# A change to a kernel

A Trainium2 kernel in raw Bass. Each change is traced through the code before it is run; then its result is given, and at the end why.

## The inputs

From the reference program:

~~~python
kernel_name = 'mk_gnn_resnorm_d4_gnn_r8_04a2d6'
~~~

The reference program's inputs, by name, type and shape:

~~~text
x: float32 [6250, 128]
src: int32 [206250]
dst: int32 [206250]
edge_attr_32: float32 [206250, 32]
edge_weight: float32 [206250]
L0_gnn_W1: float32 [128, 128]
L0_gnn_b1: float32 [128]
L0_gnn_W2: float32 [128, 128]
L0_gnn_b2: float32 [128]
L0_gnn_W3: float32 [128, 128]
L0_gnn_b3: float32 [128]
L1_gnn_Wq: float32 [128, 128]
L1_gnn_bq: float32 [128]
L1_gnn_Wk: float32 [128, 128]
L1_gnn_bk: float32 [128]
L1_gnn_Wv: float32 [128, 128]
L1_gnn_bv: float32 [128]
L1_gnn_We: float32 [32, 128]
L1_gnn_Wskip: float32 [128, 128]
L1_gnn_bskip: float32 [128]
L1_gnn_W1: float32 [128, 128]
L1_gnn_b1: float32 [128]
L1_gnn_W2: float32 [128, 128]
L1_gnn_b2: float32 [128]
L2_gnn_W_msg: float32 [128, 128]
L2_gnn_W_upd: float32 [128, 256]
L2_gnn_b_upd: float32 [128]
L3_gnn_W: float32 [128, 128]
L3_gnn_b: float32 [128]
~~~

## The kernel

This version passes the check below. Parts that the changes do not touch are left out, as marked.

~~~python
from contextlib import ExitStack
import concourse.bass as bass
from concourse import mybir
F32 = mybir.dt.float32
BF16 = mybir.dt.bfloat16
I32 = mybir.dt.int32
I16 = mybir.dt.int16
ALU = mybir.AluOpType
ACT = mybir.ActivationFunctionType
AX = mybir.AxisListType
P = 128
N_NODES = 6250
N_EDGES = 206250
WN = -(-N_NODES // P)
SLOTS = 16
HALF = SLOTS // 2
TILES = -(-(-(-N_EDGES // P)) // SLOTS) * SLOTS
ITERS = TILES // SLOTS
SUP = 4
GROUPS = TILES // SUP
# ... lines 21 to 26 stand in the diff
HC = 32
KV = 2 * P
YW = 2 * P + HEADS
GRP = 7
NG = WN // GRP
# ... lines 32 to 35 left out
LINEARS = ["conv1", "conv2", "conv3", "q", "qe", "k", "v", "attr_out", "skip", "mlp1", "mlp2",
           "msg", "upd_agg", "upd_h", "hyp"]
LIN = {n: i for i, n in enumerate(LINEARS)}
WEIGHTS = ["conv1", "conv2", "conv3", "q", "k", "v", "skip", "mlp1", "mlp2", "msg", "upd_agg", "upd_h", "hyp"]
BIASES = ["conv1", "conv2", "conv3", "q", "k", "v", "skip", "mlp1", "mlp2", "upd", "hyp"]
WI = {n: i for i, n in enumerate(WEIGHTS + ["qe", "attr_out"])}
# ... lines 42 to 45 left out
def build(nc, x_in, src_pt, dst_pt, dst_ext, wgt_pt, attr_pt, weights, we, we_t, biases, out):
    def dram(name, shape, dt):
        return nc.dram_tensor(name, shape, dt).ap()
    table = [dram(f"table{k}", (NPAD, P), F32) for k in range(5)]
    kv_table = dram("kv_table", (NPAD, KV), F32)
    v_edges = dram("v_edges", (P, TILES, P), F32)
    alpha_rows = dram("alpha_rows", (HEADS, EPAD), F32)
# ... lines 53 to 58 stand in the diff
        def sb(name, shape, dt):
            return ctx.enter_context(nc.sbuf_tensor(name, shape, dt))
        def sem(name):
            return ctx.enter_context(nc.semaphore(name))
        X = sb("X", [P, WN, P], F32)
        U0 = sb("U0", [P, TILES * HEADS], F32)
        U = U0[:, 0:WN * P].rearrange("p (w f) -> p w f", f=P)
        alpha = U0[:, :].rearrange("p (t h) -> p t h", h=HEADS)
        BIG = sb("BIG", [P, 19072], F32)
        B1 = BIG[:, 0:WN * P].rearrange("p (w f) -> p w f", f=P)
        B2 = BIG[:, WN * P:2 * WN * P].rearrange("p (w f) -> p w f", f=P)
# ... lines 70 to 83 stand in the diff
        sc_s = BIG[:, 0:HEADS * TILES].rearrange("p (h j) -> p h j", h=HEADS)
        sc_m = BIG[:, 6656:6656 + HEADS * TILES].rearrange("p (h j) -> p h j", h=HEADS)
        reset_f = BIG[:, 13120:13120 + TILES]
        reset_b = BIG[:, 13120 + TILES:13120 + 2 * TILES]
        d_cur = BIG[:, 13120 + 2 * TILES:13120 + 3 * TILES].bitcast(I32)
        sc_w = X
        iota_n = sb("iota_n", [P, NPAD], I16)
        src_i = sb("src_i", [P, TILES], I32)
        dst_f = sb("dst_f", [P, TILES], F32)
# ... lines 93 to 99 left out
        XT = work[:, GRP * P:2 * GRP * P].rearrange("p (g f) -> p g f", f=P)
        tmp7 = work[:, 2 * GRP * P:3 * GRP * P].rearrange("p (g f) -> p g f", f=P)
# ... lines 102 to 107 left out
        D = sb("D", [P, SUP, P], F32)
        a16 = sb("a16", [P, SUP * HEADS], F32)
        W = sb("W", [P, len(WI), P], F32)
        Bv = sb("Bv", [P, len(BI), P], F32)
        zeros = sb("zeros", [1, 512], F32)
        ones = sb("ones", [P, 1], F32)
        ident = sb("ident", [P, P], F32)
        thr = sb("thr", [P, 1], F32)
        thr_i = sb("thr_i", [P, 1], I32)
        negp = sb("negp", [P, WN], F32)
# ... lines 118 to 123 stand in the diff
        inorm = sb("inorm", [P, WN], F32)
        st = [sb(f"st{i}", [P, WN], F32) for i in range(6)]
        den = sb("den", [P, WN, HEADS], F32)
        fin8 = sb("fin8", [P, 16], F32)
        rowc = sb("rowc", [4, 4, 132], F32)
        cin = sb("cin", [P, 8], F32)
# ... lines 130 to 136 stand in the diff
        s_const = sem("s_const")
        s_dve = sem("s_dve")
        s_ask = sem("s_ask")
# ... lines 140 to 147 stand in the diff
        l_copied = sem("l_copied")
        l_product = sem("l_product")
        l_evac = sem("l_evac")
        l_split = sem("l_split")
        s_table = sem("s_table")
        s_slot = [sem(f"s_slot{j}") for j in range(SLOTS)]
        s_idx = sem("s_idx")
        PASSES = ["agg0", "agg1", "agg2", "agg3", "agg4"]
        p_tile = {k: sem("tile_ready_" + k) for k in PASSES + ["attA", "attC"]}
        p_hot = {k: [sem(f"hot_ready{j}_" + k) for j in range(SUP)] for k in PASSES + ["attC"]}
        p_used = {k: [sem(f"hot_used{j}_" + k) for j in range(SUP)] for k in PASSES + ["attC"]}
# ... lines 159 to 179 left out
        s_gate = sem("s_gate")
        block = ctx.enter_context(nc.Block())
        def tf_range(eng, w):
            t0 = eng.value_load(tf[0:1, bass.ds(w, 1)], min_val=0, max_val=GROUPS - 1)
            t1 = eng.value_load(tf[0:1, bass.ds(w + 1, 1)], min_val=0, max_val=GROUPS - 1)
# ... lines 185 to 188 left out
        def _(sp):
            n = [0]
            def load(dst, src):
                sp.dma_start(dst, src).then_inc(s_load, 16)
                n[0] += 16
# ... lines 194 to 200 stand in the diff
            for h in range(HEADS):
                r = slice(h * HC, (h + 1) * HC)
                sp.wait_ge(s_const, 1)
                load(W[r, WI["qe"], r], we_t[r, :])
# ... lines 205 to 208 left out
            sp.wait_ge(s_tf, 1)
            sp.dma_start(tf_dram, tf_ci[0:64, :]).then_inc(s_tables, 16)
            sp.wait_ge(s_tables, 16)
# ... lines 212 to 217 stand in the diff
                sp.dma_start(dst, U).then_inc(s_table, 16)
            def relay(k):
                base = gathered[0]
                with sp.Fori(0, ITERS) as i:
                    landed = sp.snap(i * 16 + (16 + base))
                    for j in range(SLOTS):
                        sp.wait_ge(s_slot[j], landed)
# ... lines 225 to 233 stand in the diff
            for h in range(2):
                sp.dma_start(primer[h], tf_ci[0:64, :]).then_inc(a_save[h], 16)
            base = gathered[0]
            gathered[0] += 16 * ITERS
            with sp.Fori(0, ITERS) as i:
                landed = sp.snap(i * 16 + (16 + base))
                loaded = sp.snap(i * 16 + 16)
                for h in range(2):
                    done = sp.value_load(group_done[0:1, bass.ds(i * RING + (h * 2 + 1), 1)],
                                         min_val=1, max_val=STEPS + 1)
                    sp.wait_ge(a_step, done)
                    sp.sem_inc(s_gate, 1)
# ... lines 246 to 256 left out
                    sp.sem_inc(p_tile["attA"], HALF // SUP)
# ... lines 258 to 277 left out
            for h in range(2):
                sp.wait_ge(a_save[h], (ITERS + 1) * 16)
            sp.dma_start(wgt, wgt_pt).then_inc(s_wgt, 16)
            with sp.Fori(0, ITERS) as i:
                loaded = sp.snap(i * 16 + 16)
                for h in range(2):
                    done = sp.value_load(group_done[0:1, bass.ds(i * RING + (h * 2 + 1), 1)],
                                         min_val=1, max_val=STEPS + 1)
                    sp.wait_ge(p_used["attC"][SUP - 1], done + 1)
                    sp.sem_inc(s_gate, 1)
                    hs = slice(h * HALF, (h + 1) * HALF)
                    sp.dma_start(ring2[:, hs, :], attr_pt[:, bass.ds(i * SLOTS + h * HALF, HALF), :]).then_inc(c_attr[h], 16)
                    sp.dma_start(G1[:, hs, :], v_edges[:, bass.ds(i * SLOTS + h * HALF, HALF), :]).then_inc(c_v[h], 16)
# ... lines 291 to 298 stand in the diff
            full = N_NODES // P
            rest = N_NODES - full * P
            sp.dma_start(out[0:full * P, :].rearrange("(w p) f -> p w f", p=P), X[:, 0:full, :]).then_inc(s_out, 16)
            sp.dma_start(out[full * P:N_NODES, :], X[0:rest, full, :]).then_inc(s_out, 16)
            sp.wait_ge(s_out, 32)
        @block.gpsimd
        def _(pool):
            g = nc.gpsimd
            g.memset(W[:, WI["qe"]:WI["attr_out"] + 1, :], 0.0).then_inc(s_const, 1)
            g.memset(zeros[:, :], 0.0).then_inc(s_const, 1)
            g.memset(ones[:, :], 1.0).then_inc(s_const, 1)
            g.memset(ident[:, :], 0.0).then_inc(s_const, 1)
            g.iota(iota_n[:, :], [[1, NPAD]], base=0, channel_multiplier=0).then_inc(s_const, 1)
            g.iota(thr_i[:, :], [[0, 1]], base=0, channel_multiplier=P).then_inc(s_const, 1)
# ... lines 313 to 319 stand in the diff
            pool.wait_ge(s_tf, 3)
            gathered = [0]
            def gathers(k, tab, width, writes):
                base = gathered[0]
                gathered[0] += 16 * ITERS
                pool.wait_ge(s_table, 16 * writes)
                ring = G1 if width == P else G2
                calls = base // 16 * 2
                with pool.Fori(0, ITERS) as i:
                    for h in range(2):
                        done = pool.value_load(group_done[0:1, bass.ds(i * RING + (h * 2 + 1), 1)],
                                               min_val=1, max_val=STEPS + 1)
                        pool.wait_ge(a_step if k == "attA" else p_used[k][SUP - 1], done)
                        pool.sem_inc(s_gate, 1)
                        if width == KV:
                            pool.wait_ge(a_save[h], i * 16 + 16)
                            pool.sem_inc(s_gate, 1)
                        g.tensor_copy(idx[:, h * HALF:(h + 1) * HALF],
                                      src_i[:, bass.ds(i * SLOTS + h * HALF, HALF)]).then_inc(s_idx, 1)
                        pool.wait_ge(s_idx, i * 2 + (h + 1 + calls))
                        pool.sem_inc(s_gate, 1)
                        for j in range(h * HALF, (h + 1) * HALF):
# ... lines 342 to 351 stand in the diff
                    s = te + w
                    pool.wait_ge(p_tile["attC"], te + 1)
                    pool.wait_ge(p_used["attC"][SUP - 1], s + 1)
                    pool.sem_inc(s_gate, 1)
                    eb = U0[:, bass.ds(te * (SUP * HEADS), SUP * HEADS)].rearrange("p (t h) -> p t h", h=HEADS)
                    at = ring2[:, :, :].rearrange("p a b -> p (a b)")[:, bass.ds((te % RING) * (SUP * HC), SUP * HC)]
                    yv = Y[:, bass.ds((s % 2) * (SUP * YW), SUP * YW)].rearrange("p (t f) -> p t f", f=YW)
                    for h in range(HEADS):
                        last = g.tensor_tensor(yv[:, :, P + h * HC:P + (h + 1) * HC],
# ... lines 361 to 379 stand in the diff
            def linear(name, wname=None):
                b = NG * lins[0]
                assert LIN[name] == lins[0]
                lins[0] += 1
                with pe.Fori(0, NG) as i:
                    pe.wait_ge(l_staged, i + (b + 1))
                    pe.wait_ge(l_copied, i + (b + 1))
                    for j in range(GRP):
                        last = t.transpose(psT[:, j * P:(j + 1) * P], stage[:, j, :], ident[:, :])
                    last.then_inc(l_transposed, 1)
                    pe.wait_ge(l_copied, i + (b + 2))
                    pe.wait_ge(l_evac, i + (b + 1))
                    for j in range(GRP):
                        last = t.matmul(psO[:, j * P:(j + 1) * P], XT[:, j, :], W[:, WI[wname or name], :],
                                        start=True, stop=True)
                    last.then_inc(l_product, 1)
            def windows(k, width, rhs, degree=False):
                with pe.Fori(0, WN) as w:
                    t0, t1 = tf_range(pe, w)
                    pe.wait_ge(p_bank[k], w + 1)
                    wide = width + 1 if degree else width
                    at = (w % 2) * 512
                    t.matmul(psA[:, bass.ds(at, wide)], zeros[0:1, 0:P], zeros[0:1, 0:wide], start=True, stop=False)
                    with pe.Fori(t0, t1 + 1) as tt:
                        s = tt + w
                        n_step = pe.snap(s + 1)
                        pe.wait_ge(p_tile[k], tt + 1)
                        if k == "attC":
                            pe.wait_ge(c_y, n_step)
                            pe.wait_ge(c_ya, n_step)
                        for j in range(SUP):
                            pe.wait_ge(p_hot[k][j], n_step)
                            if degree:
                                t.matmul(psA[:, bass.ds(at + width, 1)], D[:, j, :], ones[:, :], start=False, stop=False)
                            last = t.matmul(psA[:, bass.ds(at, width)], D[:, j, :], rhs(tt, s, j), start=False, stop=False)
                            last.then_inc(p_used[k][j], 1)
                    t.matmul(psA[:, bass.ds(at, wide)], zeros[0:1, 0:P], zeros[0:1, 0:wide], start=False, stop=True
# ... lines 417 to 426 stand in the diff
            linear("v")
            with pe.Fori(0, WN) as w:
                t0, t1 = tf_range(pe, w)
                qp = BIG[:, 0:WN * 384].bitcast(BF16)
                with pe.Fori(t0, t1 + 1) as tt:
# ... lines 432 to 434 left out
                    for j in range(SUP):
                        for k in range(3):
                            last = t.matmul(psA[:, bass.ds((s % 2) * 1024 + j * 256, 2 * P)],
# ... lines 438 to 449 left out
            for d in range(2):
# ... lines 451 to 454 left out
                t.transpose(psH[:, 2 * P:2 * P + 4], rowc[:, 2 + d, d:P + d], ident[0:4, 0:4]).then_inc(t_tr, 1)
            for b in range(TBLK):
# ... lines 457 to 461 left out
                for h in range(HEADS):
                    last = t.transpose(psT[:, (b % 2) * 512 + h * P:(b % 2) * 512 + h * P + nt],
                                       rows_t[0:nt, b, h, :], ident[0:nt, 0:nt])
                last.then_inc(t_tr, 1)
# ... lines 466 to 472 stand in the diff
            windows("agg4", P, ring_rhs)
        @block.scalar
        def _(act):
# ... lines 476 to 481 left out
            lins = [0]
            act.sem_inc(l_copied, 1)
            def linear():
                b = NG * lins[0]
                lins[0] += 1
                with act.Fori(0, NG) as i:
                    act.wait_ge(l_transposed, i + (b + 2))
                    act.wait_ge(l_product, i + (b + 1))
                    a.activation(XT[:, :, :], grp(psT), ACT.Copy).then_inc(l_copied, 1)
            def evacuate(k, width, dst, extra=None):
                act.sem_inc(p_bank[k], 2)
                with act.Fori(0, WN) as w:
                    act.wait_ge(p_win[k], w + 1)
                    if extra is not None:
# ... lines 496 to 509 stand in the diff
            with act.Fori(0, WN) as w:
                t0, t1 = tf_range(act, w)
                with act.Fori(t0, t1 + 1) as tt:
                    s = tt + w
                    act.wait_ge(p_tile["attA"], tt + 1)
                    act.wait_ge(a_qx, s + 1)
                    act.wait_ge(a_hot, s + 1)
                    a.activation(DTa[:, :], drow.rearrange("p a b -> p (a b)")[:, bass.ds((tt % RING) * (SUP * P), SUP * P)],
                                 ACT.Abs, bias=negp[:, bass.ds(w, 1)]).then_inc(a_abs, 1)
# ... lines 519 to 527 left out
            for b in range(TBLK):
                nt = min(P, TILES - b * P)
                act.wait_ge(t_tr, TBLK + 4 + b + 1)
                a.activation(alpha[:, b * P:b * P + nt, :].rearrange("p t h -> p h t"),
                             psT[:, (b % 2) * 512:(b % 2) * 512 + 512].rearrange("p (h c) -> p h c", h=HEADS)[:, :, 0:nt],
                             ACT.Copy).then_inc(t_cp, 1)
            evacuate("attC", YW, BIG)
            linear()
            linear()
            linear()
            on_ask(B1, B1, ACT.Tanh)
            linear()
# ... lines 540 to 546 stand in the diff
            on_ask(st[0][:, :], st[0][:, :], ACT.Sqrt)
            on_ask(st[2][:, :], st[2][:, :], ACT.Ln)
            linear()
            evacuate("agg4", P, U0)
# ... lines 551 to 554 left out
        def _(dve):
            v = nc.vector
            n = [0]
            def c(ins):
                n[0] += 1
                ins.then_inc(s_dve, 1)
                dve.wait_ge(s_dve, n[0])
            asks = [0]
            def ask(ins):
                asks[0] += 1
                ins.then_inc(s_ask, 1)
                if asks[0] < ASKS:
                    dve.wait_ge(s_reply, asks[0])
# ... lines 568 to 581 stand in the diff
            c(v.tensor_scalar(tmp_i[0:1, 0:GROUPS], tmp_i[0:1, 0:GROUPS], WN - 1, None, ALU.min))
            c(v.tensor_tensor(group_done[:, RING:], tmp_i[0:1, 0:GROUPS], iota_t, ALU.add))
# ... lines 584 to 601 stand in the diff
            dve.sem_inc(l_evac, 1)
            def linear(src, dst, bias=None, split=None):
                b = NG * lins[0]
                lins[0] += 1
                def put(i):
                    v.tensor_copy(stage[:, :, :], src[:, bass.ds(i * GRP, GRP), :]).then_inc(l_staged, 1)
                def take(i, k):
# ... lines 609 to 615 stand in the diff
                        else:
                            v.tensor_tensor(d, o, bb, ALU.add).then_inc(l_evac, 1)
                        return
                    if bias is None:
                        v.tensor_copy(tmp7[:, :, :], o).then_inc(l_split, 1)
                    else:
                        v.tensor_tensor(tmp7[:, :, :], o, bb, ALU.add).then_inc(l_split, 1)
                    base = split[1]
                    kk = base + k * 6 if isinstance(k, int) else k * 6 + base
                    dve.wait_ge(l_split, kk + 1)
                    if dst is not None and split[2]:
# ... lines 627 to 642 stand in the diff
                put(0)
                with dve.Fori(0, NG - 1) as i:
                    dve.wait_ge(l_transposed, i + (b + 2))
                    put(i + 1)
                    take(i, i)
                take(NG - 1, NG - 1)
                dve.wait_ge(l_evac, b + NG + 1)
            def seed(k):
                for j in range(SUP):
                    dve.sem_inc(p_used[k][j], 1)
            def one_hots(k, weighted=False):
                seed(k)
                with dve.Fori(0, WN) as w:
                    t0, t1 = tf_range(dve, w)
                    with dve.Fori(t0, t1 + 1) as tt:
                        s = tt + w
                        n_step = dve.snap(s + 1)
                        i0 = iota_n[:, bass.ds(w * P, P)]
                        for j in range(SUP):
                            dve.wait_ge(p_used[k][j], n_step)
                            at = bass.ds(tt * SUP + j, 1)
                            if weighted:
                                v.tensor_scalar(D[:, j, :], i0, dst_f[:, at], wgt[:, at],
                                                ALU.is_equal, ALU.mult).then_inc(p_hot[k][j], 1)
                            else:
                                v.tensor_scalar(D[:, j, :], i0, dst_f[:, at], None, ALU.is_equal).then_inc(p_hot[k][j], 1)
                dve.wait_ge(p_bank[k], WN + 2)
            def tt(o, x0, x1, op):
                c(v.tensor_tensor(o, x0, x1, op))
            def layernorm(y):
# ... lines 673 to 677 left out
                c(v.tensor_reduce(st[0][:, :], y, AX.X, ALU.add))
                ask(v.tensor_scalar(st[0][:, :], st[0][:, :], 1.0 / P, LN_EPS, ALU.mult, ALU.add))
                c(v.reciprocal(st[1][:, :], st[0][:, :]))
# ... lines 681 to 690 stand in the diff
                tt(U, U, bc(inorm[:, :], full), ALU.mult)
                tt(U, U, bias_full(f"conv{k + 1}"), ALU.add)
                if k < 2:
# ... lines 694 to 705 stand in the diff
            dve.sem_inc(a_hot, 1)
            dve.sem_inc(a_step, 1)
            with dve.Fori(0, WN) as w:
                t0, t1 = tf_range(dve, w)
                with dve.Fori(t0, t1 + 1) as te:
                    s = te + w
                    dve.wait_ge(p_tile["attA"], te + 1)
# ... lines 713 to 716 left out
                    at = ring2[:, :, :].rearrange("p a b -> p (a b)")[:, bass.ds((te % RING) * (SUP * HC), SUP * HC)]
# ... lines 718 to 794 left out
            for k in (1, 2):
# ... lines 796 to 798 left out
                c(v.tensor_scalar(B1, B1, 0.7978845608028654, None, ALU.mult))
                ask(v.tensor_tensor(B1, B1, B3, ALU.mult))
                c(v.tensor_scalar(B1, B1, 0.5, 0.5, ALU.mult, ALU.add))
# ... lines 802 to 809 stand in the diff
            c(v.tensor_scalar(U, U, 0.0, None, ALU.max))
            layernorm(U)
            tt(B1, X[:, :, :], X[:, :, :], ALU.mult)
# ... lines 813 to 856 left out
    extra = EPAD - N_EDGES
    dst = pad(a["dst"], extra, NO_NODE)
# ... lines 859 to 887 left out
~~~

## The check

Each version is built for the chip and then run in the instruction-level simulator with its race detector on. The run must end, and the outputs must be finite and agree with the reference within bounds. A version can fail by a data race, a semaphore race, a deadlock, NaN or inf, wrong values, a read of memory that it has not written, or a refusal by the build. The simulator fills memory that was never written with NaN and refuses most reads of bytes that still belong to an earlier tile.

## Change 1, to the kernel above

~~~diff
--- before.py
+++ after.py
@@ -21,6 +21,15 @@
 RING = SLOTS // SUP
 STEPS = GROUPS + WN - 1
 NPAD = WN * P
+BW = 16
+BN = NPAD // BW
+BCOL = BW * WN
+BHALF = BCOL // 2
+BSUP = 2
+BGROUPS = TILES // BSUP
+BSTEPS = BGROUPS + BN - 1
+BPB = P // BW
+HP = 3 * P + 2
 EPAD = TILES * P
 NO_NODE = 8191
 HEADS = 4
@@ -53,6 +62,8 @@
     ex_rows = dram("ex_rows", (HEADS, EPAD), F32)
     tf_dram = dram("tf_dram", (64, 1), I32)
     primer = dram("primer", (2, 64, 1), I32)
+    btf_dram = dram("btf_dram", (4 * P, 1), I32)
+    adj = dram("adj", (WN, P, NPAD), BF16)
     dst16 = dram("dst16", (1, EPAD), I16)
     ctx = ExitStack()
     with ctx:
@@ -70,14 +81,18 @@
         B3 = BIG[:, WN * YW:WN * YW + WN * P].rearrange("p (w f) -> p w f", f=P)
         qparts = BIG[:, 0:WN * 384].bitcast(BF16).rearrange("p (w k f) -> p w k f", k=3, f=2 * P)
         agg_y = BIG[:, 0:WN * YW].rearrange("p (w f) -> p w f", f=YW)
-        src_lo = BIG[:, 0:TILES]
-        src_hi = BIG[:, TILES:2 * TILES]
-        lo_hot = BIG[:, 4096:4096 + SLOTS * 64].bitcast(BF16).rearrange("p (s c) -> p s c", c=P)
-        hi_hot = BIG[:, 5120:5120 + SLOTS * 32].bitcast(BF16).rearrange("p (s c) -> p s c", c=64)
-        dq_i = BIG[:, 5888:5888 + TILES].bitcast(I32)
-        dlast_i = BIG[0:64, 8192:8192 + TILES].bitcast(I32)
-        dlast_f = BIG[0:64, 10240:10240 + TILES]
-        iota_t = BIG[0:1, 16384 + 1024:16384 + 1024 + GROUPS].bitcast(I32)
+        cols = BIG[:, 0:3 * TILES].rearrange("p (t k) -> p t k", k=3)
+        pair_hot = BIG[:, 4848:4848 + BSUP * BCOL // 2].bitcast(BF16).rearrange("p (j c) -> p j c", c=BCOL)
+        lo_hot = BIG[:, 5632:5632 + BSUP * 64].bitcast(BF16).rearrange("p (j c) -> p j c", c=P)
+        deg_hot = BIG[:, 5760:5760 + BSUP * 32].bitcast(BF16).rearrange("p (j c) -> p j c", c=64)
+        wtab = BIG[:, 5824:5824 + 2 * BN].rearrange("p (w k) -> p w k", k=2)
+        wtab_i = BIG[:, 6624:6624 + 2 * BN].bitcast(I32)
+        dq_i = BIG[:, 17424:17424 + TILES].bitcast(I32)
+        dlast_i = BIG[:, 8192:8192 + TILES].bitcast(I32)
+        dlast_f = BIG[:, 10240:10240 + TILES]
+        ADJ = BIG[:, 12800:12800 + NPAD].bitcast(BF16)
+        Hp = BIG[:, 0:WN * HP // 2].bitcast(BF16).rearrange("p (w f) -> p w f", f=HP)
+        iota_t = BIG[0:1, 7424:7424 + GROUPS].bitcast(I32)
         tmp_i = BIG[:, 12288:12288 + TILES].bitcast(I32)
         tmp_i2 = BIG[:, 14336:14336 + TILES].bitcast(I32)
         rows_t = BIG[:, 0:TBLK * 512].rearrange("p (b h c) -> p b h c", h=HEADS, c=P)
@@ -118,6 +133,13 @@
         negp_i = sb("negp_i", [P, WN], I32)
         tf_cnt = sb("tf_cnt", [P, 1], F32)
         tf_ci = sb("tf_ci", [P, 1], I32)
+        btf_cnt = sb("btf_cnt", [P, 8], F32)
+        btf_ci = sb("btf_ci", [P, 4], I32)
+        btf = sb("btf", [1, 4 * P], I32)
+        colt = sb("colt", [P, BSUP, 3], F32)
+        wof = sb("wof", [P, 2], F32)
+        pair_f32 = BIG[:, 4848:4848 + BGROUPS]
+        zeros_b = sb("zeros_b", [1, BHALF], BF16)
         tf = sb("tf", [1, 64], I32)
         group_done = sb("group_done", [1, RING + GROUPS], I32)
         onorm = sb("onorm", [P, WN], F32)
@@ -130,7 +152,7 @@
         psA = ctx.enter_context(nc.psum_tensor("psA", [P, 2048], F32))
         psT = ctx.enter_context(nc.psum_tensor("psT", [P, 1024], F32))
         psO = ctx.enter_context(nc.psum_tensor("psO", [P, 1024], F32))
-        psH = psA[:, 0:512]
+        psH = psO[:, 0:512]
         def grp(ps):
             return ps[:, 0:GRP * P].rearrange("p (g f) -> p g f", f=P)
         s_load = sem("s_load")
@@ -140,8 +162,18 @@
         s_reply = sem("s_reply")
         s_tf = sem("s_tf")
         s_tables = sem("s_tables")
-        s_hot = sem("s_hot")
-        s_hist = sem("s_hist")
+        b_hot = [sem(f"b_hot{j}") for j in range(BSUP)]
+        b_used = [sem(f"b_used{j}") for j in range(BSUP)]
+        b_win = sem("b_win")
+        b_bank = sem("b_bank")
+        b_block = sem("b_block")
+        b_stored = [sem(f"b_stored{j}") for j in range(2)]
+        b_deg = sem("b_deg")
+        b_wof = sem("b_wof")
+        b_colt = sem("b_colt")
+        d_block = [sem(f"d_block{j}") for j in range(2)]
+        d_read = [sem(f"d_read{j}") for j in range(2)]
+        d_sum = [sem(f"d_sum{j}") for j in range(2)]
         s_misc = sem("s_misc")
         l_staged = sem("l_staged")
         l_transposed = sem("l_transposed")
@@ -194,7 +226,7 @@
             load(src_i[:, :], src_pt)
             load(dst_f[:, :].bitcast(I32), dst_pt)
             load(dq_i, dst_ext[1:1 + EPAD].rearrange("(q j) -> q j", q=P))
-            load(dlast_i, dst_pt[P - 1:P, :].partition_broadcast(64).rearrange("a b c -> a (b c)"))
+            load(dlast_i, dst_pt[P - 1:P, :].partition_broadcast(P).rearrange("a b c -> a (b c)"))
             load(X[:, :, :], x_in.rearrange("(w p) f -> p w f", p=P))
             for k, wt in enumerate(weights):
                 load(W[:, k, :], wt)
@@ -212,6 +244,40 @@
             sp.dma_start(tf[0:1, :], tf_dram.rearrange("a b -> b a")).then_inc(s_tables, 16)
             sp.wait_ge(s_tf, 2)
             sp.dma_start(dst16.rearrange("a (q j) -> (a q) j", q=P), BIG[:, 16384:16384 + TILES // 2].bitcast(I16)).then_inc(s_tables, 16)
+            sp.wait_ge(s_tf, 3)
+            for k in range(4):
+                sp.dma_start(btf_dram[k * P:(k + 1) * P, :], btf_ci[:, k:k + 1]).then_inc(s_tables, 16)
+            sp.wait_ge(s_tables, 112)
+            sp.dma_start(btf[0:1, :], btf_dram.rearrange("a b -> b a")).then_inc(s_tables, 16)
+            for par in range(2):
+                sp.dma_start(primer[par], tf_ci[0:64, :]).then_inc(b_stored[par], 16)
+            with sp.Fori(0, WN // 2) as i:
+                for par in range(2):
+                    sp.wait_ge(b_block, i * 2 + (par + 1))
+                    sp.sem_inc(s_gate, 1)
+                    sp.dma_start(adj[bass.ds(i * 2 + par, 1), :, :].rearrange("a p n -> (a p) n"),
+                                 ADJ[:, par * NPAD:(par + 1) * NPAD]).then_inc(b_stored[par], 16)
+            sp.wait_ge(b_block, WN)
+            sp.dma_start(adj[WN - 1], ADJ[:, 0:NPAD]).then_inc(b_stored[0], 16)
+            sp.wait_ge(b_stored[0], ((WN + 1) // 2 + 1) * 16)
+            sp.wait_ge(b_stored[1], (WN // 2 + 1) * 16)
+            dense = [0]
+            def blocks_in():
+                n = dense[0]
+                dense[0] += 1
+                even, odd = (WN + 1) // 2, WN // 2
+                for par in range(2):
+                    if n:
+                        sp.wait_ge(d_read[par], n * (odd if par else even))
+                    sp.dma_start(ADJ[:, par * NPAD:(par + 1) * NPAD], adj[par]).then_inc(d_block[par], 16)
+                with sp.Fori(1, odd) as i:
+                    for par in range(2):
+                        sp.wait_ge(d_read[par], i + n * (odd if par else even))
+                        sp.sem_inc(s_gate, 1)
+                        sp.dma_start(ADJ[:, par * NPAD:(par + 1) * NPAD],
+                                     adj[bass.ds(i * 2 + par, 1), :, :].rearrange("a p n -> (a p) n")).then_inc(d_block[par], 16)
+                sp.wait_ge(d_read[0], odd + n * even)
+                sp.dma_start(ADJ[:, 0:NPAD], adj[WN - 1]).then_inc(d_block[0], 16)
             gathered = [0]
             def table_write(lin, dst):
                 sp.wait_ge(l_evac, NG * (LIN[lin] + 1) + 1)
@@ -225,9 +291,8 @@
                         if j % SUP == SUP - 1:
                             sp.sem_inc(p_tile[k], 1)
                 gathered[0] += 16 * ITERS
-            for k, lin in enumerate(["conv1", "conv2", "conv3"]):
-                table_write(lin, table[k].rearrange("(w p) f -> p w f", p=P))
-                relay(f"agg{k}")
+            for _ in range(3):
+                blocks_in()
             kvw = kv_table.rearrange("(w p) f -> p w f", p=P)
             table_write("k", kvw[:, :, 0:P])
             table_write("v", kvw[:, :, P:KV])
@@ -291,8 +356,8 @@
                     sp.wait_ge(c_attr[h], loaded)
                     sp.wait_ge(c_v[h], loaded)
                     sp.sem_inc(p_tile["attC"], HALF // SUP)
-            table_write("msg", table[3].rearrange("(w p) f -> p w f", p=P))
-            relay("agg3")
+            sp.wait_ge(l_evac, NG * (LIN["msg"] + 1) + 1)
+            blocks_in()
             table_write("hyp", table[4].rearrange("(w p) f -> p w f", p=P))
             relay("agg4")
             sp.wait_ge(s_ask, ASKS)
@@ -313,7 +378,10 @@
             g.iota(negp_i[:, :], [[-P, WN]], base=0, channel_multiplier=-1).then_inc(s_const, 1)
             g.iota(iota_t, [[1, GROUPS]], base=2, channel_multiplier=0).then_inc(s_const, 1)
             g.memset(group_done[:, 0:RING], 1).then_inc(s_const, 1)
-            pool.wait_ge(s_const, 9)
+            g.memset(zeros_b[:, :], 0.0).then_inc(s_const, 1)
+            g.iota(wtab_i[:, 0:BN], [[BCOL, BN]], base=0, channel_multiplier=0).then_inc(s_const, 1)
+            g.iota(wtab_i[:, BN:2 * BN], [[64, BN]], base=0, channel_multiplier=0).then_inc(s_const, 1)
+            pool.wait_ge(s_const, 12)
             g.affine_select(out=ident[:, :], in_=ident[:, :], compare_op=ALU.not_equal, fill=1.0,
                             base=0, pattern=[[-1, P]], channel_multiplier=1).then_inc(s_const, 1)
             pool.wait_ge(s_load, LOADS * 16)
@@ -342,10 +410,7 @@
                             g.indirect_dma_start(out=ring[:, j, :], out_offset=None, in_=tab,
                                                  in_offset=bass.IndirectOffsetOnAxis(ap=idx[:, j:j + 1], axis=0)
                                                  ).then_inc(s_slot[j], 16)
-            gathers("agg0", table[0], P, 1)
-            gathers("agg1", table[1], P, 2)
-            gathers("agg2", table[2], P, 3)
-            gathers("attA", kv_table, KV, 5)
+            gathers("attA", kv_table, KV, 2)
             with pool.Fori(0, WN) as w:
                 t0, t1 = tf_range(pool, w)
                 with pool.Fori(t0, t1 + 1) as te:
@@ -361,19 +426,49 @@
                                                at.rearrange("p (t c) -> p t c", c=HC),
                                                eb[:, :, h:h + 1].to_broadcast([P, SUP, HC]), ALU.mult)
                     last.then_inc(c_ya, 1)
-            gathers("agg3", table[3], P, 6)
-            gathers("agg4", table[4], P, 7)
+            gathers("agg4", table[4], P, 3)
         @block.tensor
         def _(pe):
             t = nc.tensor
-            pe.wait_ge(s_const, 10)
+            pe.wait_ge(s_const, 13)
             pe.wait_ge(s_load, LOADS * 16)
-            t.matmul(psH[:, 0:64], zeros[0:1, 0:P], zeros[0:1, 0:64], start=True, stop=False)
-            with pe.Fori(0, ITERS) as i:
-                for j in range(SLOTS):
-                    pe.wait_ge(s_hot, i * (2 * SLOTS) + 2 * (j + 1))
-                    t.matmul(psH[:, 0:WN], lo_hot[:, j, :], hi_hot[:, j, 0:WN], start=False, stop=False).then_inc(s_hist, 1)
-            t.matmul(psH[:, 0:64], zeros[0:1, 0:P], zeros[0:1, 0:64], start=False, stop=True).then_inc(s_hist, 1)
+            pe.wait_ge(s_tables, 128)
+            t.matmul(psH[:, 0:64], zeros_b[0:1, 0:P], zeros_b[0:1, 0:64], start=True, stop=False)
+            with pe.Fori(0, BN) as w:
+                t0 = pe.value_load(btf[0:1, bass.ds(w, 1)], min_val=0, max_val=BGROUPS - 1)
+                t1 = pe.value_load(btf[0:1, bass.ds(w + 1, 1)], min_val=0, max_val=BGROUPS - 1)
+                pe.wait_ge(b_bank, w + 1)
+                at = [bass.ds((w % 2) * 1024 + q * 512, BHALF) for q in range(2)]
+                for q in range(2):
+                    t.matmul(psA[:, at[q]], zeros_b[0:1, 0:P], zeros_b[0:1, 0:BHALF], start=True, stop=False)
+                with pe.Fori(t0, t1 + 1) as tt:
+                    n_step = pe.snap(tt + w + 1)
+                    for j in range(BSUP):
+                        pe.wait_ge(b_hot[j], n_step + 1 if j == BSUP - 1 else n_step)
+                        for q in range(2):
+                            t.matmul(psA[:, at[q]], lo_hot[:, j, :], pair_hot[:, j, q * BHALF:(q + 1) * BHALF], start=False, stop=False)
+                        t.matmul(psH[:, 0:64], lo_hot[:, j, :], deg_hot[:, j, :], start=False, stop=False).then_inc(b_used[j], 1)
+                for q in range(2):
+                    last = t.matmul(psA[:, bass.ds((w % 2) * 1024 + q * 512, 2)], zeros_b[0:1, 0:P], zeros_b[0:1, 0:2], start=False, stop=True)
+                last.then_inc(b_win, 1)
+            t.matmul(psH[:, 0:64], zeros_b[0:1, 0:P], zeros_b[0:1, 0:64], start=False, stop=True).then_inc(b_deg, 1)
+            dense = [0]
+            def adjacency_product(k):
+                n = dense[0]
+                dense[0] += 1
+                even, odd = (WN + 1) // 2, WN // 2
+                wide = 3 * P + (1 if k == 0 else 0)
+                def block_of(par, i, base, first):
+                    pe.wait_ge(d_block[par], i * 16 + (base + 1) * 16)
+                    pe.wait_ge(d_sum[par], i + (base + 1))
+                    for c in range(WN):
+                        last = t.matmul(psA[:, par * 512:par * 512 + wide], ADJ[:, par * NPAD + c * P:par * NPAD + (c + 1) * P],
+                                        Hp[:, c, 0:wide], start=(c == 0), stop=(c == WN - 1))
+                    last.then_inc(d_read[par], 1)
+                with pe.Fori(0, odd) as i:
+                    block_of(0, i, n * even, False)
+                    block_of(1, i, n * odd, False)
+                block_of(0, odd, n * even, False)
             lins = [0]
             pe.sem_inc(l_transposed, 1)
             pe.sem_inc(l_product, 1)
@@ -417,10 +512,9 @@
                              ).then_inc(p_win[k], 1)
             def ring_rhs(tt, s, j):
                 return G[:, bass.ds((tt % RING) * (SUP * P) + j * P, P)]
-            pe.wait_ge(s_tables, 48)
             for k, name in enumerate(["conv1", "conv2", "conv3"]):
                 linear(name)
-                windows(f"agg{k}", P, ring_rhs, degree=(k == 0))
+                adjacency_product(k)
             linear("q")
             linear("qe")
             linear("k")
@@ -466,7 +560,7 @@
             windows("attC", YW, lambda tt, s, j: Y[:, bass.ds((s % 2) * (SUP * YW) + j * YW, YW)])
             for name in ["attr_out", "skip", "mlp1", "mlp2", "msg"]:
                 linear(name)
-            windows("agg3", P, ring_rhs)
+            adjacency_product(3)
             linear("upd_agg")
             linear("upd_h")
             linear("hyp")
@@ -496,14 +590,28 @@
                         a.activation(extra[:, bass.ds(w, 1)], psA[:, bass.ds((w % 2) * 512 + width, 1)], ACT.Copy)
                     a.activation(dst[:, bass.ds(w * width, width)], psA[:, bass.ds((w % 2) * 512, width)], ACT.Copy
                                  ).then_inc(p_bank[k], 1)
+            act.wait_ge(s_tables, 128)
+            act.sem_inc(b_bank, 2)
+            def block_out(par, i):
+                act.wait_ge(b_stored[par], i * 16 + 16)
+                done = i * 2 * BPB + par * BPB
+                blk = ADJ[:, par * NPAD:(par + 1) * NPAD].rearrange("p (h d) -> p h d", d=P)
+                for k in range(BPB):
+                    act.wait_ge(b_win, done + (k + 1))
+                    ps = psA[:, (k % 2) * 1024:(k % 2) * 1024 + 1024].rearrange("p (q c) -> p q c", q=2)[:, :, 0:BHALF]
+                    a.activation(blk[:, :, k * BW:(k + 1) * BW].rearrange("p h (q d) -> p h q d", q=2),
+                                 ps.rearrange("p q (d h) -> p h q d", h=WN), ACT.Copy).then_inc(b_bank, 1)
+                act.wait_ge(b_bank, done + (BPB + 2))
+                act.sem_inc(b_block, 1)
+            with act.Fori(0, WN // 2) as i:
+                for par in range(2):
+                    block_out(par, i)
+            block_out(0, WN // 2)
             on_ask(st[0][:, :], st[0][:, :], ACT.Sqrt)
             linear()
-            evacuate("agg0", P, U0, extra=inorm)
             on_ask(st[0][:, :], st[0][:, :], ACT.Sqrt)
             linear()
-            evacuate("agg1", P, U0)
             linear()
-            evacuate("agg2", P, U0)
             on_ask(st[0][:, :], st[0][:, :], ACT.Sqrt)
             for _ in range(4):
                 linear()
@@ -540,7 +648,6 @@
             on_ask(B1, B1, ACT.Tanh)
             on_ask(st[0][:, :], st[0][:, :], ACT.Sqrt)
             linear()
-            evacuate("agg3", P, U0)
             linear()
             linear()
             on_ask(st[0][:, :], st[0][:, :], ACT.Sqrt)
@@ -568,14 +675,14 @@
             def bc(ap, shape):
                 return ap.unsqueeze(2).to_broadcast(shape)
             full = [P, WN, P]
-            dve.wait_ge(s_const, 10)
+            dve.wait_ge(s_const, 13)
             dve.wait_ge(s_load, LOADS * 16)
             c(v.tensor_copy(thr[:, :], thr_i[:, :]))
             c(v.tensor_copy(negp[:, :], negp_i[:, :]))
             c(v.tensor_scalar(tf_cnt[:, :], thr[:, :], float(NPAD), float(NO_NODE), ALU.is_ge, ALU.mult))
             c(v.tensor_tensor(thr[:, :], thr[:, :], tf_cnt[:, :], ALU.add))
             c(v.tensor_copy(dlast_f, dlast_i))
-            c(v.tensor_scalar(tmp_i2[0:64, 0:GROUPS].bitcast(F32), dlast_f[:, SUP - 1::SUP], thr[0:64, :], None, ALU.is_lt, ALU.add, accum_out=tf_cnt[0:64, :]))
+            c(v.tensor_scalar(tmp_i2[0:64, 0:GROUPS].bitcast(F32), dlast_f[0:64, SUP - 1::SUP], thr[0:64, :], None, ALU.is_lt, ALU.add, accum_out=tf_cnt[0:64, :]))
             c(v.tensor_scalar(tf_cnt[0:64, :], tf_cnt[0:64, :], float(GROUPS - 1), None, ALU.min))
             v.tensor_copy(tf_ci[0:64, :], tf_cnt[0:64, :]).then_inc(s_tf, 1)
             c(v.tensor_scalar(tmp_i[0:1, 0:GROUPS], dlast_i[0:1, SUP - 1::SUP], 7, None, ALU.arith_shift_right))
@@ -584,18 +691,49 @@
             c(v.tensor_copy(tmp_i2, dst_f[:, :].bitcast(I32)))
             c(v.tensor_copy(dst_f[:, :], tmp_i2))
             v.tensor_copy(BIG[:, 16384:16384 + TILES // 2].bitcast(I16), dq_i).then_inc(s_tf, 1)
+            for k in range(4):
+                c(v.tensor_scalar(btf_cnt[:, 4 + k:5 + k], thr_i[:, :], 1.0 / BPB, float(k * NPAD // WN * BW), ALU.mult, ALU.add))
+                c(v.tensor_scalar(tf_cnt[:, :], btf_cnt[:, 4 + k:5 + k], float(NPAD), float(NO_NODE), ALU.is_ge, ALU.mult))
+                c(v.tensor_tensor(btf_cnt[:, 4 + k:5 + k], btf_cnt[:, 4 + k:5 + k], tf_cnt[:, :], ALU.add))
+                c(v.tensor_scalar(pair_f32, dlast_f[:, BSUP - 1::BSUP], btf_cnt[:, 4 + k:5 + k], None, ALU.is_lt, ALU.add,
+                                  accum_out=btf_cnt[:, k:k + 1]))
+            c(v.tensor_scalar(btf_cnt[:, 0:4], btf_cnt[:, 0:4], float(BGROUPS - 1), None, ALU.min))
+            v.tensor_copy(btf_ci[:, :], btf_cnt[:, 0:4]).then_inc(s_tf, 1)
+            c(v.tensor_copy(wtab.rearrange("p w k -> p k w"), wtab_i.rearrange("p (k w) -> p k w", k=2)))
             c(v.tensor_scalar(tmp_i, src_i[:, :], P - 1, None, ALU.bitwise_and))
-            c(v.tensor_copy(src_lo, tmp_i))
-            c(v.tensor_scalar(tmp_i2, src_i[:, :], 7, None, ALU.arith_shift_right))
-            c(v.tensor_copy(src_hi, tmp_i2))
-            dve.sem_inc(s_tf, 1)
-            dve.sem_inc(s_hist, 1)
-            with dve.Fori(0, ITERS) as i:
-                for j in range(SLOTS):
-                    dve.wait_ge(s_hist, i * SLOTS + 1)
-                    v.tensor_scalar(lo_hot[:, j, :], iota_n[:, 0:P], src_lo[:, bass.ds(i * SLOTS + j, 1)], None, ALU.is_equal).then_inc(s_hot, 1)
-                    v.tensor_scalar(hi_hot[:, j, :], iota_n[:, 0:64], src_hi[:, bass.ds(i * SLOTS + j, 1)], None, ALU.is_equal).then_inc(s_hot, 1)
-            dve.wait_ge(s_hist, TILES + 2)
+            c(v.tensor_copy(cols[:, :, 1], tmp_i))
+            c(v.tensor_scalar(tmp_i, src_i[:, :], 7, None, ALU.arith_shift_right))
+            c(v.tensor_copy(tmp_i.bitcast(F32), tmp_i))
+            c(v.tensor_scalar(cols[:, :, 0], dst_f[:, :], float(WN), None, ALU.mult))
+            c(v.tensor_tensor(cols[:, :, 0], cols[:, :, 0], tmp_i.bitcast(F32), ALU.add))
+            c(v.tensor_copy(tmp_i2, dst_f[:, :]))
+            c(v.tensor_scalar(tmp_i2, tmp_i2, 4, None, ALU.arith_shift_right))
+            c(v.tensor_scalar(cols[:, :, 2], tmp_i2, 64.0, None, ALU.mult))
+            c(v.tensor_tensor(cols[:, :, 2], cols[:, :, 2], tmp_i.bitcast(F32), ALU.add))
+            dve.wait_ge(s_tables, 128)
+            for j in range(BSUP):
+                dve.sem_inc(b_used[j], 1)
+            dve.sem_inc(b_hot[BSUP - 1], 1)
+            with dve.Fori(0, BN) as w:
+                t0 = dve.value_load(btf[0:1, bass.ds(w, 1)], min_val=0, max_val=BGROUPS - 1)
+                t1 = dve.value_load(btf[0:1, bass.ds(w + 1, 1)], min_val=0, max_val=BGROUPS - 1)
+                dve.wait_ge(b_hot[BSUP - 1], t0 + w + 1)
+                v.tensor_copy(wof[:, :], wtab[:, bass.ds(w, 1), :].rearrange("p a k -> p (a k)")).then_inc(b_wof, 1)
+                dve.wait_ge(b_wof, w + 1)
+                dve.sem_inc(s_gate, 1)
+                with dve.Fori(t0, t1 + 1) as tt:
+                    n_step = dve.snap(tt + w + 1)
+                    dve.wait_ge(b_hot[BSUP - 1], n_step)
+                    v.tensor_copy(colt[:, :, :], cols[:, bass.ds(tt * BSUP, BSUP), :]).then_inc(b_colt, 1)
+                    dve.wait_ge(b_colt, n_step)
+                    for j in range(BSUP):
+                        dve.wait_ge(b_used[j], n_step)
+                        v.tensor_scalar(lo_hot[:, j, :], iota_n[:, 0:P], colt[:, j, 1:2], None, ALU.is_equal)
+                        v.tensor_scalar(deg_hot[:, j, :], iota_n[:, 0:64], wof[:, 1:2], colt[:, j, 2:3], ALU.add, ALU.is_equal)
+                        v.tensor_scalar(pair_hot[:, j, :], iota_n[:, 0:BCOL], wof[:, 0:1], colt[:, j, 0:1], ALU.add, ALU.is_equal
+                                        ).then_inc(b_hot[j], 1)
+            dve.wait_ge(b_deg, 1)
+            c(v.memset(Hp[:, :, 3 * P:HP], 1.0))
             ask(v.tensor_scalar(st[0][:, :], psH[:, 0:WN], 1.0, None, ALU.max))
             c(v.reciprocal(onorm[:, :], st[0][:, :]))
             lins = [0]
@@ -609,7 +747,7 @@
                     dve.wait_ge(l_product, i + (b + 2))
                     o = grp(psO)
                     bb = None if bias is None else Bv[:, BI[bias], :].unsqueeze(1).to_broadcast([P, GRP, P])
-                    d = dst[:, bass.ds(i * GRP, GRP), :]
+                    d = None if dst is None else dst[:, bass.ds(i * GRP, GRP), :]
                     if split is None:
                         if bias is None:
                             v.tensor_copy(d, o).then_inc(l_evac, 1)
@@ -627,16 +765,19 @@
                         v.tensor_copy(d, tmp7[:, :, :]).then_inc(l_split, 1)
                     else:
                         dve.sem_inc(l_split, 1)
+                    def part_of(q):
+                        if split[3]:
+                            return Hp[:, bass.ds(i * GRP, GRP), q * P:(q + 1) * P]
+                        return qparts[:, bass.ds(i * GRP, GRP), q, split[0]:split[0] + P]
                     for q in range(2):
-                        part = qparts[:, bass.ds(i * GRP, GRP), q, split[0]:split[0] + P]
+                        part = part_of(q)
                         v.tensor_copy(part, tmp7[:, :, :]).then_inc(l_split, 1)
                         dve.wait_ge(l_split, kk + 3 + 2 * q)
                         if q == 0:
                             v.tensor_tensor(tmp7[:, :, :], tmp7[:, :, :], part, ALU.subtract).then_inc(l_split, 1)
                             dve.wait_ge(l_split, kk + 4)
                         else:
-                            last = v.tensor_tensor(qparts[:, bass.ds(i * GRP, GRP), 2, split[0]:split[0] + P],
-                                                   tmp7[:, :, :], part, ALU.subtract)
+                            last = v.tensor_tensor(part_of(2), tmp7[:, :, :], part, ALU.subtract)
                     last.then_inc(l_split, 1)
                     dve.wait_ge(l_split, kk + 6)
                     dve.sem_inc(l_evac, 1)
@@ -681,10 +822,30 @@
                 tt(X[:, :, :], X[:, :, :], bc(st[1][:, :], full), ALU.mult)
             def bias_full(b):
                 return Bv[:, BI[b], :].unsqueeze(1).to_broadcast(full)
+            dense = [0]
+            def block_sums(k):
+                n = dense[0]
+                dense[0] += 1
+                even, odd = (WN + 1) // 2, WN // 2
+                if n == 0:
+                    for par in range(2):
+                        dve.sem_inc(d_sum[par], 1)
+                def take_block(par, i, base, b):
+                    dve.wait_ge(d_read[par], i + (base + 1))
+                    ps = psA[:, par * 512:par * 512 + 3 * P].rearrange("p (k f) -> p f k", k=3)
+                    if k == 0:
+                        v.tensor_copy(inorm[:, bass.ds(b, 1)], psA[:, par * 512 + 3 * P:par * 512 + 3 * P + 1])
+                    v.tensor_reduce(U[:, bass.ds(b, 1), :].rearrange("p a f -> p (a f)"), ps, AX.X, ALU.add).then_inc(d_sum[par], 1)
+                with dve.Fori(0, odd) as i:
+                    take_block(0, i, n * even, i * 2)
+                    take_block(1, i, n * odd, i * 2 + 1)
+                take_block(0, odd, n * even, WN - 1)
+                dve.wait_ge(d_sum[0], (n + 1) * even + 1)
+                dve.wait_ge(d_sum[1], (n + 1) * odd + 1)
             tt(U, X[:, :, :], bc(onorm[:, :], full), ALU.mult)
             for k in range(3):
-                linear(U, U)
-                one_hots(f"agg{k}")
+                linear(U, None, split=(0, 6 * NG * k, False, True))
+                block_sums(k)
                 if k == 0:
                     ask(v.tensor_scalar(st[0][:, :], inorm[:, :], 1.0, None, ALU.max))
                     c(v.reciprocal(inorm[:, :], st[0][:, :]))
@@ -694,12 +855,12 @@
                     c(v.tensor_scalar(U, U, 0.0, None, ALU.max))
                     tt(U, U, bc(onorm[:, :], full), ALU.mult)
             layernorm(U)
-            linear(X[:, :, :], U, bias="q", split=(0, 0, True))
-            linear(U, U, split=(P, 6 * NG, False))
+            linear(X[:, :, :], U, bias="q", split=(0, 18 * NG, True, False))
+            linear(U, U, split=(P, 24 * NG, False, False))
             linear(X[:, :, :], U, bias="k")
-            dve.wait_ge(s_table, 16 * 4)
+            dve.wait_ge(s_table, 16)
             linear(X[:, :, :], U, bias="v")
-            dve.wait_ge(s_table, 16 * 5)
+            dve.wait_ge(s_table, 32)
             c(v.memset(U0[:, :], 0.0))
             dve.sem_inc(a_qfree, 2)
             dve.sem_inc(a_qx, 2)
@@ -802,8 +963,8 @@
                 tt(B3, B3, B1, ALU.mult)
             tt(U, U, B3, ALU.add)
             layernorm(U)
-            linear(X[:, :, :], U)
-            one_hots("agg3")
+            linear(X[:, :, :], None, split=(0, 30 * NG, False, True))
+            block_sums(3)
             linear(U, U)
             linear(X[:, :, :], B1, bias="upd")
             tt(U, U, B1, ALU.add)
~~~

### Trace

1. The diff, in order.
- Constants: BW=16, BN=392, BCOL=784, BHALF=392, BGROUPS=808, BPB=8, HP=386. WN=49, NPAD=6272, TILES=1616 and NG=7 stay.
- DRAM: `btf_dram` and `adj` are added.
- BIG views: cols, pair_hot, lo_hot, deg_hot, wtab, wtab_i, dq_i, dlast, ADJ, Hp, iota_t.
- New SBUF: btf_cnt, btf_ci, btf, colt, wof, zeros_b.
- psH moves from psA to psO.
- Semaphores `b_*` and `d_*` replace s_hot and s_hist.
- SP: btf transfer, block stores to `adj`, and `blocks_in` replaces four table writes and relays.
- Pool: three more constants, and four gathers removed.
- PE: block build, plus `adjacency_product` in place of agg0 to agg3.
- ACT: `block_out` added, four evacuations removed.
- DVE: window table, block one-hots, split into Hp, `block_sums`, new split bases.

2. Do the BIG views collide? In floats: cols 0–4848, pair_hot to 5632, lo_hot to 5760, deg_hot to 5824, wtab to 6608, wtab_i 6624–7408, iota_t 7424–7828, dlast_i 8192–9808, dlast_f 10240–11856, tmp_i 12288–13904, tmp_i2 14336–15952, staging 16384–17192, dq_i 17424–19040. ADJ is 12800–19072 and Hp is 0–9457. ACT writes ADJ only after `s_tables` 128 and `b_win`, both past the staging DMA and past DVE's uses of tmp_i. The Hp memset follows `b_deg`. These are closed. SBUF growth is about 3 KiB, and the total cannot be formed from the printed lines.

3. Constants and tables. Pool increments s_const 12 times, then the affine_select makes 13, matching the waits. s_tables runs 16, 32, 48, then four more to 112, then 128. Threshold k,p is 16p+2048k, so entry w=128k+p is 16w. Entry 392 gives 6272, is raised by 8191, counts 808 pairs and clips to 807. Entry 0 counts zero. Consecutive windows share a pair, so step tt+w is continuous.

4. Can a one-hot be overwritten early? b_used starts at 1. Step 0 waits for 1, and step 5 waits for 6, meaning five PE releases. colt at step s waits `b_hot[1] >= s+1`, seed plus s finished steps. wof waits for t0+w+1, the same count. PE waits b_hot[0]≥s+1 and b_hot[1]≥s+2. DVE is strict FIFO, and the Trainium skill's TensorE page says matmuls complete in program order, so one release on the last matmul covers all. Closed.

5. PSUM during the build. Window w uses banks 2(w%2)+q of psA with 392 columns each, and psH is in a psO bank. b_bank starts at 2: w=0 waits 1, w=2 waits 3, after window 0 is evacuated. `done` is 16i+8par, even, so k%2 is the window's parity. A column is d·49+h with 8 values of d per half, which the `(d h)` rearrangement undoes. Last block: done=384, windows 384–391. The closing matmul covers only 2 columns, but the clear was per bank and stop changes no data. psH is read by DVE after b_deg, and psO is next written only after DVE seeds l_evac. Closed.

6. Stores. ACT waits `b_stored[par] >= 16i+16`: the primer at i=0, the first store at i=1. SP finally waits 26·16 and 25·16, equal to 25+1 and 24+1 transfers. `primer` is rewritten later, after these waits.

7. Loads into ADJ. For n=0, loads of blocks 0 and 1 need nothing more. i=1 waits d_read 1, and the last waits d_read[0]≥24. For n=1 the first waits are 25 and 24. PE waits d_block (i+25n+1)·16 on parity 0. One DMA is in flight per semaphore. ADJ itself is protected. Before the fourth call SP waits for the msg l_evac, so B3, which overlaps ADJ, is finished with.

8. Who orders Hp's writes by DVE before PE's reads? Writer: `linear(U, None, split=(0, 6 * NG * k, False, True))`, through `part_of(q)` into Hp for groups of 7 windows. Reader: `Hp[:, c, 0:wide]` for c = 0..48. The reader's only waits are `pe.wait_ge(d_block[par], ...)` and `pe.wait_ge(d_sum[par], i + (base + 1))`.
For k=0: d_sum is seeded inside `block_sums(0)` under `if n == 0`, after linear has waited `l_evac >= b + NG + 1`. PE cannot start before that. Closed for k=0.

9. k=1. After the first product d_sum[0] = 1+25 = 26. PE's first wait in `adjacency_product(1)` is i=0, base=25: 26. It was met before the second linear even began. The seed is not repeated at n=1. d_block[0] must reach 26·16. SP issues that load once d_read[0] is 25, with no l_evac wait between the loops of `for _ in range(3): blocks_in()`. So this wait says nothing about Hp either.

10. Does PE's own `linear("conv2")` cover it? Its group i waits `l_evac >= i + (b + 1)`. At i=6 that is b+7, meaning groups 0–5 were taken. PE then issues group 6's products with `last.then_inc(l_product, 1)` and leaves the function, with no wait for b+8. DVE, after l_product b+8, still has to run the add-free copy to tmp7, three Hp parts and two subtractions for windows 42–48, each with a semaphore wait. Meanwhile PE may enter block 0 and read Hp at c=42..48. The only thing between them is 42 matmuls of issue time. No semaphore orders the pair.

11. Did the removed code hold this? Formerly table_write waited for l_evac, the gathers followed, and p_tile passed that on to PE. Those waits went with `relay` and `gathers`. For k=3 the new line `sp.wait_ge(l_evac, NG * (LIN["msg"] + 1) + 1)` before `blocks_in()` restores an order through d_block. k=1 and k=2 have no such line.

12. Remaining places. block_sums waits d_read per block, and d_sum protects the psA bank before the next start. The split bases 0, 42, 84, 18·7, 24·7 and 30·7 agree with six increments per group. Hp's ones columns are used only at k=0. Some lines of the attention section are left out, but they come later than k=1.

13. Weighing: build phase, tables and ADJ handshakes close. The conv2 product reads the last seven Hp windows with nothing ordering it after DVE's writes, and this holds on every schedule as a missing order. Stale values could follow, but the race detector should report the unordered access first. Forecast: a data race on Hp at conv2.

Verdict before the run: it fails with a data race (chance of passing: 5 in 100).

### Result

The version failed with a data race.

~~~text
RaceCondition: Single-core race (core 0)
READ(BIG) without proper synchronization with prior op WRITE(BIG) which is DVE instruction #9017, but this READ is only synchronized with DVE instructions through #9015.
Prior Instruction I-3513 : DVE TensorCopy out=[dt.bfloat16@BIG_set+16212:[[38144, 128], [386, 7], [1, 128]]] in=[dt.float32@work_set+1792:[[2688, 128], [1, 896]]]  update:S[l_split]++1
Current Instruction I-1290 :  PE Matmult out=[dt.float32@psA_set:[[2048, 128], [1, 384]]] in=[dt.bfloat16@BIG_set+16212:[[38144, 128], [1, 384]], dt.bfloat16@BIG_set+30976:[[38144, 128], [1, 128]]] start_tensor_calc=False stop_tensor_calc=False tile_size=(128, 128) tile_position=(0, 0) 
~~~

## Trying a fix

Step 10 found it: 16212 is 42·386 and 30976 is 25600 + 42·128, so PE reads window 42 of `Hp` on parity 0, ordered through DVE #9015, against copy #9017. PE must wait for the last group's `l_evac`; inside `adjacency_product` that covers all four products.

~~~diff
--- before.py
+++ after.py
@@ -459,4 +459,5 @@
                 even, odd = (WN + 1) // 2, WN // 2
                 wide = 3 * P + (1 if k == 0 else 0)
+                pe.wait_ge(l_evac, NG * lins[0] + 1)
                 def block_of(par, i, base, first):
                     pe.wait_ge(d_block[par], i * 16 + (base + 1) * 16)
~~~

`lins[0]` already counts the linear just issued, so the waits are 8, 15, 22 and 85, each DVE's closing count with its seed. DVE reaches them before `block_sums` waits on PE, so no cycle arises, and later `l_evac` increments follow the product. No space is added. Risk remains in the attention section and the fourth product, unrun with this change and partly unprinted, but the printed handshakes there close. Chance of passing: 86 in 100.

The patched version passed the check.

The run confirms that the missing order at `Hp` was the fault, and the check reports no second one behind it; the patched version was not run on a chip. The patch cures the fault. It gives up some overlap: in the second and third products PE can no longer multiply windows 0–41 while DVE splits the last group. For the first and fourth products the wait repeats an order already there. By the printed code, the same wait placed before the matmul for c = 42 would order the pair too and keep that overlap; that form was not run.

## Why change 1 failed

The deciding rule is in the Trainium skill's overview: engines run independently, and unsynchronised access to the same memory is a real hazard. The removed table write and gathers had carried the order from DVE to PE. A chip could therefore read stale `Hp` values. The matmuls ahead of the read may hide this in time but guarantee nothing.

The trace in hindsight. The forecast was right. Step 10 decided it, and the run of the patched version bears it out: one wait on the last group's `l_evac` was enough. Steps 8 and 9 hold too: they explain why k=0 is safe and why `d_sum` at 26 is no barrier later. The SBUF sum in step 2 and the attention section in step 12 touch left-out lines, but the finding does not rest on them. The pair belongs to conv2: counting the printed DVE instructions, #9015 is the last of group 5 in conv2's split and #9017 is group 6's first copy into `Hp`. The width of 384 also rules out the first product, which is 385 wide.

To carry over. When a change removes a path that carried an order between engines, such as a DRAM round trip, check that each read still waits for the write of the bytes it reads, those of the producer's last group included. A pipelined loop's own waits may stop one group short, and a seed placed after the first producer protects only the first call.
